# Rearranged beat plan for the attention-output transposes and the V projection in beats 4 to 6 of the PixArt block

A Trainium2 kernel in Tile, reviewed for correctness before it was run.

## The reference

~~~python
import numpy as np
import jax
import jax.numpy as jnp
def _softmax(x, axis=-1):
    return jax.nn.softmax(x, axis=axis)
def _gelu(x):
    return jax.nn.gelu(x, approximate=True)
def _silu(x):
    return jax.nn.silu(x)
def _sigmoid(x):
    return jax.nn.sigmoid(x)
def _layernorm(x, axis=-1, eps=1e-05):
    m = jnp.mean(x, axis=axis, keepdims=True)
    v = jnp.var(x, axis=axis, keepdims=True)
    return (x - m) / jnp.sqrt(v + eps)
def _scatter_add(tgt, idx, src, axis=0):
    return tgt.at[idx].add(src)
def _segment_sum(src, seg, n):
    return jax.ops.segment_sum(src, seg, n)
kernel_name = 'mk_pixart_seq_d1_seqx_r4_5fe24f'
def setup_inputs(seed: int=0):
    np.random.seed(seed)
    _w = jnp.asarray
    def _rec_inputs():
        import jax
        import jax.numpy as jnp
        _rk = jax.random.key(seed)
        x = -0.0002928 + 1 * jax.random.normal(jax.random.fold_in(_rk, 1), (16, 256, 256), jnp.float32)
        _lenS = 256 - jax.random.randint(jax.random.fold_in(_rk, 7), (16,), 0, max(1, 256 // 4) + 1, jnp.int32)
        _lenS2 = 256 - jax.random.randint(jax.random.fold_in(_rk, 8), (16,), 0, max(1, 256 // 4) + 1, jnp.int32)
        cond_1024 = 0.0061147 + 1.02565 * jax.random.normal(jax.random.fold_in(_rk, 11), (16, 256), jnp.float32)
        _ctx_1024P = jax.random.normal(jax.random.fold_in(_rk, 12), (16, 16, 256), jnp.float32)
        _ctx_1024c = jax.random.dirichlet(jax.random.fold_in(_rk, 512), 0.3 * jnp.ones((16,), jnp.float32), (16, 256))
        _ctx_1024t = jnp.einsum('bsk,bkd->bsd', _ctx_1024c, _ctx_1024P)
        _ctx_1024t = _ctx_1024t * jax.lax.rsqrt(jnp.mean(jnp.square(_ctx_1024t)) + 1e-12) * 0.953939
        ctx_1024 = -0.00265004 + 0.998804 * (_ctx_1024t + 0.3 * jax.random.normal(jax.random.fold_in(_rk, 612), (16, 256, 256), jnp.float32))
        return (x, cond_1024, ctx_1024)
    x, cond_1024, ctx_1024 = _rec_inputs()
    def _L0_xcond_setup():
        import jax, jax.numpy as jnp
        import numpy as np
        LN_EPS = 1e-06
        def _ln(x):
            mu = jnp.mean(x, axis=-1, keepdims=True)
            var = jnp.var(x, axis=-1, keepdims=True)
            return (x - mu) * jax.lax.rsqrt(var + LN_EPS)
        key = jax.random.key(seed)
        H, NH = (256, 16)
        B, N, S = (4, 256, 77)
        MLP = int(H * 4.0)
        ks = jax.random.split(key, 20)
        s = 1.0 / np.sqrt(H)
        return {'x': jax.random.normal(ks[0], (B, N, H), jnp.float32), 'c': jax.random.normal(ks[1], (B, H), jnp.float32), 'context': jax.random.normal(ks[2], (B, S, H), jnp.float32), 'W_mod': jax.random.normal(ks[3], (H, 6 * H), jnp.float32) * s, 'b_mod': jnp.zeros((6 * H,), jnp.float32), 'W_qkv': jax.random.normal(ks[4], (H, 3 * H), jnp.float32) * s, 'b_qkv': jnp.zeros((3 * H,), jnp.float32), 'W_proj': jax.random.normal(ks[5], (H, H), jnp.float32) * s, 'b_proj': jnp.zeros((H,), jnp.float32), 'W_qc': jax.random.normal(ks[6], (H, H), jnp.float32) * s, 'b_qc': jnp.zeros((H,), jnp.float32), 'W_kvc': jax.random.normal(ks[7], (H, 2 * H), jnp.float32) * s, 'b_kvc': jnp.zeros((2 * H,), jnp.float32), 'W_cproj': jax.random.normal(ks[8], (H, H), jnp.float32) * s, 'b_cproj': jnp.zeros((H,), jnp.float32), 'W_mlp1': jax.random.normal(ks[9], (H, MLP), jnp.float32) * s, 'b_mlp1': jnp.zeros((MLP,), jnp.float32), 'W_mlp2': jax.random.normal(ks[10], (MLP, H), jnp.float32) * (1.0 / np.sqrt(MLP)), 'b_mlp2': jnp.zeros((H,), jnp.float32)}
    _L0_xcond_all = _L0_xcond_setup()
    _L0_xcond_in = {k: v for k, v in _L0_xcond_all.items() if k in ('W_mod', 'b_mod', 'W_qkv', 'b_qkv', 'W_proj', 'b_proj', 'W_qc', 'b_qc', 'W_kvc', 'b_kvc', 'W_cproj', 'b_cproj', 'W_mlp1', 'b_mlp1', 'W_mlp2', 'b_mlp2')}
    del _L0_xcond_all
    return {'x': x, 'cond_1024': cond_1024, 'ctx_1024': ctx_1024, 'L0_xcond_W_mod': _L0_xcond_in['W_mod'], 'L0_xcond_b_mod': _L0_xcond_in['b_mod'], 'L0_xcond_W_qkv': _L0_xcond_in['W_qkv'], 'L0_xcond_b_qkv': _L0_xcond_in['b_qkv'], 'L0_xcond_W_proj': _L0_xcond_in['W_proj'], 'L0_xcond_b_proj': _L0_xcond_in['b_proj'], 'L0_xcond_W_qc': _L0_xcond_in['W_qc'], 'L0_xcond_b_qc': _L0_xcond_in['b_qc'], 'L0_xcond_W_kvc': _L0_xcond_in['W_kvc'], 'L0_xcond_b_kvc': _L0_xcond_in['b_kvc'], 'L0_xcond_W_cproj': _L0_xcond_in['W_cproj'], 'L0_xcond_b_cproj': _L0_xcond_in['b_cproj'], 'L0_xcond_W_mlp1': _L0_xcond_in['W_mlp1'], 'L0_xcond_b_mlp1': _L0_xcond_in['b_mlp1'], 'L0_xcond_W_mlp2': _L0_xcond_in['W_mlp2'], 'L0_xcond_b_mlp2': _L0_xcond_in['b_mlp2']}
def reference(x, cond_1024, ctx_1024, L0_xcond_W_mod, L0_xcond_b_mod, L0_xcond_W_qkv, L0_xcond_b_qkv, L0_xcond_W_proj, L0_xcond_b_proj, L0_xcond_W_qc, L0_xcond_b_qc, L0_xcond_W_kvc, L0_xcond_b_kvc, L0_xcond_W_cproj, L0_xcond_b_cproj, L0_xcond_W_mlp1, L0_xcond_b_mlp1, L0_xcond_W_mlp2, L0_xcond_b_mlp2):
    import jax
    import jax.numpy as jnp
    def _L0_xcond_ref(x, c, context, W_mod, b_mod, W_qkv, b_qkv, W_proj, b_proj, W_qc, b_qc, W_kvc, b_kvc, W_cproj, b_cproj, W_mlp1, b_mlp1, W_mlp2, b_mlp2):
        import jax, jax.numpy as jnp
        import numpy as np
        LN_EPS = 1e-06
        def _ln(x):
            mu = jnp.mean(x, axis=-1, keepdims=True)
            var = jnp.var(x, axis=-1, keepdims=True)
            return (x - mu) * jax.lax.rsqrt(var + LN_EPS)
        B, N, H = x.shape
        NH = 16
        hd = H // NH
        scale = hd ** (-0.5)
        c_proj = jax.nn.silu(c) @ W_mod + b_mod
        shift_a, scale_a, gate_a, shift_m, scale_m, gate_m = jnp.split(c_proj, 6, axis=-1)
        def modulate(t, shift, sc):
            return t * (1 + sc[:, None]) + shift[:, None]
        x_norm = modulate(_ln(x), shift_a, scale_a)
        qkv = x_norm @ W_qkv + b_qkv
        q, k, v = jnp.split(qkv, 3, axis=-1)
        q = q.reshape(B, N, NH, hd).transpose(0, 2, 1, 3)
        k = k.reshape(B, N, NH, hd).transpose(0, 2, 1, 3)
        v = v.reshape(B, N, NH, hd).transpose(0, 2, 1, 3)
        attn_w = jax.nn.softmax(jnp.einsum('bhqd,bhkd->bhqk', q, k) * scale, axis=-1)
        attn_out = jnp.einsum('bhqk,bhkd->bhqd', attn_w, v)
        attn_out = attn_out.transpose(0, 2, 1, 3).reshape(B, N, H)
        attn_out = attn_out @ W_proj + b_proj
        x = x + gate_a[:, None] * attn_out
        S = context.shape[1]
        q_c = _ln(x) @ W_qc + b_qc
        kv_c = _ln(context) @ W_kvc + b_kvc
        k_c, v_c = jnp.split(kv_c, 2, axis=-1)
        q_c = q_c.reshape(B, N, NH, hd).transpose(0, 2, 1, 3)
        k_c = k_c.reshape(B, S, NH, hd).transpose(0, 2, 1, 3)
        v_c = v_c.reshape(B, S, NH, hd).transpose(0, 2, 1, 3)
        c_attn_w = jax.nn.softmax(jnp.einsum('bhqd,bhsd->bhqs', q_c, k_c) * scale, axis=-1)
        c_attn_out = jnp.einsum('bhqs,bhsd->bhqd', c_attn_w, v_c)
        c_attn_out = c_attn_out.transpose(0, 2, 1, 3).reshape(B, N, H)
        c_attn_out = c_attn_out @ W_cproj + b_cproj
        x = x + c_attn_out
        x_norm2 = modulate(_ln(x), shift_m, scale_m)
        h = jax.nn.gelu(x_norm2 @ W_mlp1 + b_mlp1)
        h = h @ W_mlp2 + b_mlp2
        x = x + gate_m[:, None] * h
        return x
    x = _L0_xcond_ref(x, cond_1024, ctx_1024, L0_xcond_W_mod, L0_xcond_b_mod, L0_xcond_W_qkv, L0_xcond_b_qkv, L0_xcond_W_proj, L0_xcond_b_proj, L0_xcond_W_qc, L0_xcond_b_qc, L0_xcond_W_kvc, L0_xcond_b_kvc, L0_xcond_W_cproj, L0_xcond_b_cproj, L0_xcond_W_mlp1, L0_xcond_b_mlp1, L0_xcond_W_mlp2, L0_xcond_b_mlp2)
    return x
_drawn_inputs = setup_inputs
def setup_inputs(seed=0):
    import zlib
    import numpy as np
    out = dict(_drawn_inputs(seed))
    spreads = {'L0_xcond_b_mod': (0.0, 0.1),
     'L0_xcond_b_qkv': (0.0, 0.1),
     'L0_xcond_b_proj': (0.0, 0.1),
     'L0_xcond_b_qc': (0.0, 0.571),
     'L0_xcond_b_kvc': (0.0, 0.1),
     'L0_xcond_b_cproj': (0.0, 0.1),
     'L0_xcond_b_mlp1': (0.0, 0.1),
     'L0_xcond_b_mlp2': (0.0, 0.1)}
    factors = {}
    for name, (base, spread) in spreads.items():
        noise = np.random.default_rng([zlib.crc32(name.encode()), seed]).standard_normal(out[name].shape)
        drawn = base * np.exp(spread * noise) if base else spread * noise
        out[name] = jnp.asarray(drawn.astype(out[name].dtype))
    for name, factor in factors.items():
        out[name] = (out[name] * factor).astype(out[name].dtype)
    return out
~~~

## The kernel before

This version deadlocked:

~~~text
DeadlockException: Deadlock detected!
Tile psT_as0_1121 (needed by I-1122, InstMatmult from kernel.py::40) is waiting for a slot of tag 'tr' of pool 'psum' (bufs=2); all of that tag's slots are held by o_1_1_1102, psm_2_0_1113.
If the tiles on a line above must be live at the same time, raise bufs= for their tag or give some of them another tag.
  line 1108, in kernel: with _tile.TileContext(nc, schedule_with_timeline_sim=True) as tc:
~~~

Parts that the change does not touch are left out, as marked.

~~~python
from collections import defaultdict
from itertools import chain
from contextlib import ExitStack
import concourse.bass as bass
import concourse.tile as tile
from concourse import mybir
from concourse.masks import make_identity
from concourse._compat import with_exitstack
F32 = mybir.dt.float32
F32R = mybir.dt.float32r
AF = mybir.ActivationFunctionType
ALU = mybir.AluOpType
AX = mybir.AxisListType
P = 128
EPS = 1e-6
@with_exitstack
def pixart_block(
    ctx: ExitStack,
    tc: tile.TileContext,
    x, cond, ctxt,
    W_mod, b_mod, W_qkv, W_proj, b_proj, W_qc, W_kvc,
    W_cproj, b_cproj, W_mlp1, W_mlp2, b_mlp2, bias_rows,
    out,
):
    nc = tc.nc
    B, N, H = x.shape
    NH = 16
    HD = H // NH
    SCALE = HD ** -0.5
    NT = N // P
    KC = H // P
    MLP = W_mlp1.shape[1]
    NF = MLP // P
# ... lines 34 to 42 left out
    E_ = {'CUT': 8, 'LN': {'s': 'pool', 'c': 'pool', 'q': 'pool'}, 'ON': (1, 1, 1), 'L0': -16, 'L1': 1, 'S0': -7, 'A0': 0, 'T0': 1, 'S1': 5, 'A1': 7, 'L2': 9, 'T1': 9, 'S2': 32, 'AP': 23, 'DV': (0, 1), 'HP': (1, 0), 'BZ': {}, 'AV': {1: [(1, 2), (1, 3)], 9: [(0, 0), (0, 1)]}, 'AHEAD': (0, 0, 0, 0, 0, 2), 'TW': {(21, 6): 'cb', (23, 5): 'u0', (23, 7): 'u1', (25, 2): 'u2', (27, 3): 'u3', (27, 7): 'h2a', (28, 0): 'l2 h0p u5', (28, 2): 'h1p', (28, 4): 'h3p', (28, 7): 'u4 u6', (29, 0): 'l3d', (29, 1): 'l0', (29, 2): 'l1', (29, 7): 'h5p', (30, 1): 'u7 h6d h7p', (30, 3): 'h4p', (31, 1): 'l4 l6d', (31, 2): 'l5d x2', (31, 4): 'l7', (31, 7): 'b2'}, 'BE': 'G0 av P g0 A1 G1 G2 N1 F7 g1 S0 PF s2 G3 aT aL p2 a2 G4 x3 b3 S1 S2 T2 C r0 G5 S3 G6 S4 s3 CF x4 F8 g2 G7 S5 F9 p3 S6 G8 a3 r1 G9 F10 G10 T3 g3 b4 S7 s4 F11 S8 S9 F12 G11 p4 a4 F13 r2 S10 G12 x5', 'XP': 1, 'IL': 1, 'MF': 0, 'SH': 4, 'RAMP': 1, 'HA': 1, 'MP': 16, 'W': (7, 1, 0, 0), 'PRE': 'load z0kp silu b12 turn brow L0a z0qp L0b b4 L0d T0t hik scale lok sc1 lg L1a b5 T0h L1b T0l ld2 one0 shift b3 K0a bk hiq lc L1d lp L2a K0m loq K0h T1t K0y0p T1h K0l K0x0 bq hiv K0l0 T1l z1qp K0x1 K0l1 Q0a Q0m K1a K0y1p lov Q0h Q0l Q0x1 K1b Q0l0 bv z1kp V0a Q0l1 Q0x0 Q1a Q1b L2b Q1y0 K1x0 V0b K1l b9 Q0y0p Q0y1p Q1l', 'SL': {(-1, 0): 'L2c ld3 K1l0 K1y1', (-1, 1): 'Q1l0 T2t Q1y1 V1a T2h Q1x0 K1l1 K1x1 T2p', (-1, 2): 'wm V1b Q1x1 z2kp vone', (-1, 3): 'ga K1y0', (-1, 4): 'pb M0 Q1l1 ld4 gs L3a', (-1, 5): 'L3b L3p one1', (-1, 6): 'one2 K2a L3c K2m', (-1, 7): 'z2qp mods cb', (0, 0): 'gm lx sp0', (0, 2): 'sp1 sc2', (0, 3): 'sp3', (0, 6): 'sp2', (1, 4): 'sp4'}}
    PE = InOrder(nc.tensor, True)
    ACT, DVE, POOL, SP = (InOrder(e, True) for e in (nc.scalar, nc.vector, nc.gpsimd, nc.sync))
    const = ctx.enter_context(tc.tile_pool(name="const", bufs=1))
    work = ctx.enter_context(tc.tile_pool(name="work", bufs=2))
    dram = ctx.enter_context(tc.tile_pool(name="dram", bufs=2, space=bass.MemoryType.DRAM))
    psum = ctx.enter_context(tc.tile_pool(name="psum", bufs=2, space=bass.MemoryType.PSUM))
    LONG, SHORT = "gen", "tr"
    ps_turn = [0]
    def ps_gen(name, tag=None):
# ... lines 53 to 56 left out
        return psum.tile([P, 512], F32, tag=tag, name=name, bufs=2)
    wz = const.tile([P, P], F32, name="wz")
    DVE.memset(wz, 0.0)
    ident = const.tile([P, P], F32, name="ident")
    make_identity(nc, ident)
    mhalf = const.tile([P, 2], F32, name="mhalf")
    POOL.memset(mhalf, -0.5)
    big = [const.tile([P, 2, 8, N], F32R, name=f"big{i}") for i in range(3)]
    vts = [const.tile([P, NT, NH, 32], F32, name=f"v{i}") for i in range(3)]
    mxs = [const.tile([P, 160], F32, name=f"mx{i}") for i in range(3)]
    for t_ in mxs:
        POOL.memset(t_, 0.0)
    wself = const.tile([P, 16, H], F32R, name="wself")
    ones = const.tile([8, N], F32, name="ones")
    DVE.memset(ones, 1.0)
    BMOD, BQKV, BQC, BKVC, BM1 = 0, 12, 18, 20, 24
    ct_ = work.tile([B, 2, H], F32, tag="qkh", name="c_sb", bufs=3)
    c_sb, th = ct_[:, 0], ct_[:, 1]
    SP.dma_start(c_sb, cond)
    X = {}
    def tok(ap, b):
        return ap[b].rearrange("(t p) h -> p t h", p=P)
    def load_x(b):
        X[b] = work.tile([P, NT, H], F32, tag="x", name=f"x_{b}", bufs=5)
        SP.dma_start(X[b], tok(x, b))
    brow = const.tile([32, P], F32, name="brow")
    def stage(w_ap, c0, name, tag="pt", bufs=5, t=None, q=SP):
        if t is None:
            t = work.tile([P, KC, H], F32, tag=tag, name=name, bufs=bufs)
# ... lines 86 to 90 left out
    def wtile(name, c):
        return [const.tile([P, KC, c], F32R, name=f"{name}{s}") for s in ("h", "l")]
# ... lines 93 to 95 left out
    cpT = const.tile([P, 12, B], F32, name="cpT")
    bqkv = const.tile([P, 6, B], F32, name="bqkv")
    sc1 = const.tile([P, 2, 2, B], F32, name="sc1")
    bT = const.tile([P, 32], F32, name="bT")
    sT = const.tile([P, KC, B], F32, name="sT")
    cb = const.tile([P, H], F32, name="cb")
    gd = dram.tile([B, 4, H], F32, name="gd", bufs=1)
    cd = dram.tile([1, H], F32, name="cd", bufs=1)
    st = psum.tile([P, 2, 512], F32, tag="st", name="st", bufs=1)
    sp = [psum.tile([P, 512], F32, tag=f"s{r}", name=f"s{r}", bufs=1) for r in range(2)]
# ... lines 106 to 122 left out
    ts = [work.tile([P, 2, KC, H], F32, tag="pt", name=f"wf{i}", bufs=5) for i in range(3)]
    wm0, wm1, wk, wq, wv = (ts[i // 2][:, i % 2] for i in range(5))
    dummy = const.tile([P, 2], F32, name="dummy")
    def f_load():
        X[0] = work.tile([P, NT, H], F32, tag="x", name="x_0", bufs=5)
# ... lines 128 to 163 left out
    def f_loads_g():
        gb = work.tile([B, 2, 2, H], F32, tag="pt", name="gb", bufs=5)
# ... lines 166 to 171 left out
    def f_loads_c():
        cB.extend([const.tile([1, H], F32, name="bc"), stage(W_cproj, 0, "wcp_f", "x1", 7)])
# ... lines 174 to 203 left out
    def f_rows(i):
        w_ap = (W_proj, W_cproj)[i]
        t = turned[4 * i] = work.tile([P, KC, H], F32, tag="x1", name=f"wrow{i}", bufs=7)
# ... lines 207 to 211 left out
    def f_wm():
        wm.extend(stage(W_mod, c * H, f"wmod{c}", "x1", 7) for c in (3, 4))
        gm.append(stage(W_mod, 5 * H, "wmod5", "x1", 7))
        gm.append(work.tile([B, 2, H], F32, tag="x1", name="gB", bufs=7))
# ... lines 216 to 232 left out
    def layernorm(src, name):
        o = Box()
        def stats():
            o.st = work.tile([P, NT, 6], F32, tag="bnst", name=f"st_{name}")
            for t in range(NT):
                DVE.bn_stats(o.st[:, t], src()[:, t])
        def rstd(power=True):
            o.mv = work.tile([P, NT, 2], F32, tag="bnmv", name=f"mv_{name}")
            for t in range(NT):
                DVE.bn_aggr(o.mv[:, t], o.st[:, t])
            o.rs = work.tile([P, NT], F32, tag="rstd", name=f"rs_{name}")
# ... lines 244 to 248 left out
        def apply(eng=E_['LN'].get(name[0])):
            o.xn = work.tile([P, NT, H], F32, tag="xn", name=f"xn_{name}", bufs=3)
# ... lines 251 to 258 left out
        def shift():
            o.nb = work.tile([P, NT], F32, tag="nb", name=f"nb_{name}")
# ... lines 261 to 267 left out
    HALF = 0.53
    def after(name):
        gate = PE.nop()
        tc.add_manual_dep(gate.ins, name, mybir.DependencyInfo(
# ... lines 272 to 284 left out
    def transposed(src, name, scale=None, pool=False, bias=None):
# ... lines 286 to 293 left out
        def evac():
            y = o.y = work.tile([P, KC, N], F32, tag="y", name=f"y_{name}", bufs=2)
# ... lines 296 to 301 left out
        def cut():
            hi = work.tile([P, KC, N], F32R, tag="xTh", name=f"xTh_{name}", bufs=5)
            lo = work.tile([P, KC, N], F32R, tag="xTl", name=f"xTl_{name}", bufs=5)
# ... lines 305 to 307 left out
        def high():
            hi = work.tile([P, KC, N], F32R, tag="xTh", name=f"xTh_{name}", bufs=5)
            lo = work.tile([P, KC, N], F32R, tag="xTl", name=f"xTl_{name}", bufs=5)
# ... lines 311 to 325 left out
        def low_pool():
            hi, lo = o.xT
            y = work.tile([P, KC, N], F32, tag="y", name=f"y_{name}", bufs=2)
# ... lines 329 to 387 left out
    def to_stack(W, src, bias, dst, which, name):
# ... lines 389 to 399 left out
        def high():
            o.hi = work.tile([P, KC, N], F32R, tag="qkh", name=f"h_{name}", bufs=3)
            for f in range(KC):
                ACT.activation(o.hi[:, f], o.ps[:, f * N:(f + 1) * N], AF.Identity, bias=bias[f])
        def low():
            o.lo = work.tile([P, KC, N], F32R, tag="qkl", name=f"l_{name}", bufs=3)
# ... lines 406 to 408 left out
        def low_pool():
            o.lo = work.tile([P, KC, N], F32R, tag="qkl", name=f"l_{name}", bufs=3)
            y = work.tile([P, KC, N], F32, tag="A", name=f"y_{name}", bufs=1)
# ... lines 412 to 445 left out
    G = {}
    X2d = dram.tile([B, N, H], F32, name="x2d", bufs=1)
    def load(u):
# ... lines 449 to 452 left out
        else:
            u.ct = work.tile([P, NT, H], F32, tag="c", name=f"c_{u.b}")
# ... lines 455 to 457 left out
    def build_pre(u):
        b = u.b
        u.mx = mxs[u.n % 3]
        if u.kind == "s":
            ln = layernorm(lambda: X[b], f"s{b}")
            u.ln = [ln]
            T = transposed(lambda: ln.xn, f"s{b}", [sc1[:, 0, f, b:b + 1] for f in range(KC)])
# ... lines 465 to 468 left out
        else:
            lc = layernorm(lambda: u.ct, f"c{b}")
            lx = layernorm(lambda: X1[b], f"q{b}")
            u.ln = [lc, lx]
            Tc = transposed(lambda: lc.xn, f"c{b}", pool=True)
            Tx = transposed(lambda: lx.xn, f"q{b}", pool=True)
            u.T = [Tc, Tx]
# ... lines 476 to 478 left out
    def build_post(u):
        b, name = u.b, f"{u.kind}{u.b}"
        W = Wp if u.kind == "s" else Wcp
        o = Box()
        def begin():
            if u.kind == "c":
                return
            G[b] = work.tile([P, 2, H], F32, tag="g", name=f"g_{b}", bufs=3)
            SP.dma_start(G[b].rearrange("p a h -> p (a h)"),
                         gd[b, 0:2].rearrange("a h -> (a h)").partition_broadcast(P))
        def gate():
            if u.kind == "c":
                return
            o.xg = work.tile([P, NT, H], F32, tag="x1", name=f"xg_{b}", bufs=7)
# ... lines 493 to 500 left out
        def norm(hf):
            if hf == 0:
                o.A = work.tile([P, NT, H], F32, tag="A", name=f"A_{name}", bufs=1)
            pv = o.ps.rearrange("p (t g c) -> p t g c", t=NT, g=8)
            rc = work.tile([P, NT, 8, 1], F32, tag="rc", name=f"rc{hf}_{name}")
            DVE.reciprocal(rc, pv[:, :, :, HD:HD + 1])
            A = o.A[:, :, P * hf:P * hf + P].rearrange("p t (g i) -> p t g i", g=8)
# ... lines 508 to 518 left out
        def end():
            t1 = work.tile([P, NT, H], F32, tag="t1", name=f"t1_{name}")
            o.t1 = t1
            ACT.copy(t1.rearrange("p t h -> p (t h)"), o.ps)
        def add():
# ... lines 524 to 528 left out
            else:
                POOL.tensor_tensor(t1, t1, X1[b], ALU.add)
                o.out = t1
        def store():
            if u.kind == "c":
                SP.dma_start(tok(X2d, b), o.out)
        def finish():
            o.out = work.tile([P, NT, H], F32, tag="t1", name=f"t1_{name}")
            DVE.tensor_tensor(o.out.rearrange("p t h -> p (t h)"), o.ps,
                              X1[b].rearrange("p t h -> p (t h)"), ALU.add)
            store()
        o.finish = finish
        o.W, o.src, o.tok, o.name = W, aT, True, f"P_{name}"
        o.aT, o.begin, o.gate, o.turn, o.norm, o.proj, o.end, o.add, o.store = aT, begin, gate, turn, norm, proj, end, add, store
        u.post, o.halves, o.n = o, halves, u.n
    def heads(g):
# ... lines 545 to 577 left out
    def m_send(u, hf):
        m = work.tile([P, P], F32R, tag="m", name=f"m_{u.n}_{hf}", bufs=1)
# ... lines 580 to 590 left out
    def exp(u, pair, st):
        u.pt[pair] = work.tile([P, 2, NT, N], F32, tag="pt", name=f"pt_{u.n}_{pair}", bufs=5)
# ... lines 593 to 625 left out
    def av_keep(u, i):
        if i % 2 == 0:
            u.oT.append(work.tile([P, 2, N], F32, tag="oT", name=f"oT_{u.n}_{i}"))
# ... lines 629 to 635 left out
    OCOST = 0.91
# ... lines 637 to 650 left out
    M = {}
    def mlp_load(b):
# ... lines 653 to 655 left out
        m.xt = work.tile([P, NT, H], F32, tag="x" if b > 1 else "c", name=f"x2_{b}", bufs=5 if b > 1 else 2)
# ... lines 657 to 665 left out
    def mlp_gates(b):
        m = M[b]
        m.g = work.tile([P, 2, H], F32, tag="g", name=f"gm_{b}", bufs=3)
        SP.dma_start(m.g.rearrange("p a h -> p (a h)"),
                     gd[b, 2:4].rearrange("a h -> (a h)").partition_broadcast(P))
    def mlp_residual(b):
        m = M[b]
        m.xg = work.tile([P, NT, H], F32, tag="x1", name=f"xmg_{b}", bufs=7)
        DVE.tensor_tensor(m.xg, m.xt, bc_t(m.g[:, 1]), ALU.add)
    def mlp_T(b):
# ... lines 676 to 681 left out
        y = work.tile([P, KC, N], F32, tag="y", name=f"xTf_m{b}", bufs=2)
# ... lines 683 to 694 left out
    TURN = 6
    def mlp_turn(b):
        m = M[b]
        m.z = work.tile([P, 4, KC, NT * 32], F32, tag="xn", name=f"z_{b}", bufs=3)
        m.y = work.tile([P, 4, KC, NT * 32], F32, tag="y", name=f"yT_{b}", bufs=2)
# ... lines 700 to 715 left out
    NCH = NF // 2
# ... lines 717 to 720 left out
        M[b].h[c] = ph
    def to_hidden(b, c, src, park):
        o = Box()
        o.W, o.src, o.tok, o.name = [w[:, :, c * 2 * P:(c + 1) * 2 * P] for w in W1], src, False, f"h_{b}_{c}"
        def keep():
            kept = park() if callable(park) else park
            for j in range(2):
                f = BM1 + 2 * c + j
                ACT.activation(kept[:, j], o.ps[:, j * N:(j + 1) * N], AF.Identity, bias=bT[:, f:f + 1])
            M[b].h[c] = kept
            M[b].kept.append(c)
        o.high = o.keep = keep
        o.low = o.send_high = o.send_low = lambda: None
        return o
    def ahead_of_mlp(n, b):
        u = Box()
        u.n, u.kind, u.b = n, "m", b
        m = M[b] = M.get(b) or Box()
        if not hasattr(m, "h"):
            m.h, m.hT, m.kept = {}, {}, []
        return u
    def mlp_gelu(b, c):
        ph = M[b].h.pop(c)
        homes = (("pt", 5), ("qkh", 3), ("qkl", 3))
        if b == 0 and c:
            homes = (("x1", 7),) + (homes[1:] if c < 3 else (("xTh", 5), ("xTl", 5)))
        hf, hh, hl = [work.tile([P, 2, N], t, tag=tag, name=f"{n}_{b}_{c}", bufs=bufs)
                      for n, t, (tag, bufs) in zip(("hf", "hh", "hl"), (F32, F32R, F32R), homes)]
        for dst in (hf, hh):
            if c in M[b].kept:
                ACT.activation(dst, ph, AF.Gelu_apprx_tanh)
                continue
            for j in range(2):
                f = BM1 + 2 * c + j
                src, to = ph[:, j], dst[:, j]
                if b >= TURN:
                    src = src.rearrange("p (a t c) -> p a t c", a=4, t=NT)
                    to = to.rearrange("p (t a c) -> p a t c", a=4, t=NT)
                ACT.activation(to, src, AF.Gelu_apprx_tanh, bias=bT[:, f:f + 1])
        POOL.tensor_tensor(hl, hf, hh, ALU.subtract)
        M[b].hT[c] = (hh, hl)
    def mlp_second(b, c):
        m = M[b]
        hT = m.hT.pop(c)
        if c == 0:
            m.po = [side((st, sp)[b % 2], t)[:, :H] for t in range(NT)]
        done = c == NCH - 1
        if done:
            t1 = work.tile([P, NT, H], F32, tag="t1", name=f"mt_{b}")
            y = work.tile([P, NT, H], F32, tag="x1", name=f"y_{b}", bufs=7)
        for t in range(NT):
            mm3_tok(m.po[t], hT, t, [W2[0][:, 2 * c:2 * c + 2], W2[1][:, 2 * c:2 * c + 2]],
                    kn=2, start=(c == 0), stop=done)
            if done and b == B - 1:
                DVE.tensor_tensor(t1[:, t], m.po[t], m.g[:, 0], ALU.mult)
                DVE.tensor_tensor(y[:, t], m.xg[:, t], t1[:, t], ALU.add)
                SP.dma_start(tok(out, b)[:, t], y[:, t])
        if done and b < B - 1:
            for t in range(NT):
                DVE.tensor_tensor(t1[:, t], m.po[t], m.g[:, 0], ALU.mult)
            DVE.tensor_tensor(y, m.xg, t1, ALU.add)
            SP.dma_start(tok(out, b), y)
    W1 = [wself[:, 8 * i:8 * i + 8].rearrange("p (k c) h -> p k (c h)", k=KC) for i in range(2)]
    W2 = [big[2][:, 0], big[2][:, 1]]
    wf = {}
    steps = {"x": mlp_load, "b": mlp_bias, "s": mlp_stats, "p": lambda b: M[b].ln.pow(), "a": mlp_apply,
             "r": mlp_residual, "g": mlp_gates, "T": mlp_T, "F": lambda j: mlp_first(j // NCH, j % NCH),
             "G": lambda j: mlp_gelu(j // NCH, j % NCH), "S": lambda j: mlp_second(j // NCH, j % NCH)}
    def tail_word(w):
        if w == "cb":
            SP.dma_start(cb, cd[0].partition_broadcast(P))
            return
        c, j = w[0], int(w[1:].rstrip("dpa"))
        if c in steps:
            steps[c](j)
            return
        if c == "u":
            if j < 4:
                wf[j] = stage(W_mlp1, j * H, f"w1_{j}", "x")
            else:
                wf[j] = work.tile([P, 2, H], F32, tag="x", name=f"w2_{j}", bufs=5)
                SP.dma_start(wf[j], W_mlp2[(j - 4) * H:(j - 3) * H].rearrange("(k p) c -> p k c", p=P))
            return
        hi, lo = [(w1[:, :, j * H:(j + 1) * H] if j < 4 else w2[:, 2 * j - 8:2 * j - 6]) for w1, w2 in zip(W1, W2)]
        if c == "h":
            {"d": DVE.tensor_copy, "p": POOL.tensor_copy, "a": ACT.copy}[w[2]](hi, wf[j])
        else:
            (DVE if w[2:] == "d" else POOL).tensor_tensor(lo, wf[j], hi, ALU.subtract)
    for u in units:
        build_pre(u)
        build_post(u)
    at = defaultdict(list)
    u0, u1 = units[:2]
    def one_rows(i):
        for par in range(2):
            SP.dma_start(big[i][par * 64 + 63:par * 64 + 64, 1].bitcast(F32), ones)
    u2 = units[2]
    word = {}
    for n, v in (("0", u0), ("1", u1), ("2", u2)):
        for c in "KQV":
            o = getattr(v, c)
            for k, f in zip("abc", o.steps):
                word[c + n + k] = f
        for k, f in zip("abc", v.ln[0].steps):
            word["L" + n + k] = f
        word["L" + n + "d"] = lambda v=v: v.ln[0].steps[2]("dve")
        word["L" + n + "e"] = lambda v=v: v.ln[0].steps[2]("act")
        word["T" + n + "a"] = lambda v=v: (v.T[0].turn(), v.T[0].high())
        word["T" + n + "b"] = v.T[0].low
    for n, v in (("0", u0), ("1", u1), ("2", u2)):
        word["T" + n + "t"], word["T" + n + "h"], word["T" + n + "l"] = v.T[0].parts
        word["T" + n + "p"] = v.T[0].low_pool
        for c in "KQ":
            o = getattr(v, c)
            word[c + n + "l"] = o.parts[2]
            word[c + n + "m"], word[c + n + "h"] = o.third, o.high
            word[c + n + "p"] = o.low_pool
            for f in range(KC):
                for q, k in enumerate("xyl"):
                    word[f"{c}{n}{k}{f}"] = lambda o=o, q=q, f=f: o.send(f, q)
                    word[f"{c}{n}{k}{f}p"] = lambda o=o, q=q, f=f: o.send(f, q, POOL)
            word[c + n + "s"] = lambda o=o: [o.send(f, q) for f in range(KC) for q in range(3)]
    for n in range(2):
        for i in range(16):
            word[f"s{n}.{i}"] = lambda n=n, i=i: in_turn(s_tile(units[n], i // 4, i // 2 % 2, i % 2))
        for h in range(2):
            word[f"m{n}.{h}"] = lambda n=n, h=h: m_part(units[n], h)
    for n in range(3):
        word[f"one{n}"] = lambda n=n: one_rows(n)
    for n in range(3):
        for h, c in enumerate("qk"):
            for e, q in (("", DVE), ("p", POOL)):
                word[f"z{n}{c}{e}"] = lambda n=n, h=h, q=q: q.memset(big[n][:, h].bitcast(F32), 0.0)
    for n in range(40):
        word[f"b{n}"] = lambda n=n: busy(n, sp[0])
        word[f"d{n}"] = lambda n=n: busy(n, ps_gen("ps_warm", SHORT))
        word[f"c{n}"] = lambda n=n: busy(n, st[:, 1])
    for n in (2, 3, 4):
        word[f"ld{n}"] = lambda n=n: load(units[n])
    u3 = units[3]
    for k, f in zip("abpc", (u3.ln[0].steps[0], lambda: u3.ln[0].steps[1](False), u3.ln[0].pow, u3.ln[0].steps[2])):
        word["L3" + k] = f
    word["M0"] = lambda: m_part(u0, 0)
    for i in range(5):
        word[f"sp{i}"] = lambda i=i: f_split(i)
    word["vone"] = lambda: [POOL.memset(v[:, :, :, HD:], 1.0) for v in vts]
    for n, f in (("load", f_load), ("silu", f_silu), ("turn", f_turn), ("brow", f_brow),
                 ("scale", f_scale), ("sc1", f_sc1), ("shift", f_shift),
                 ("lg", f_loads_g), ("lp", f_loads_p), ("lc", f_loads_c), ("lx", f_loads_x),
                 ("ga", f_ga), ("pb", f_pb), ("gs", f_gs), ("cb", f_cb),
                 ("wm", f_wm), ("mods", f_mods), ("sc2", f_sc2), ("gm", f_gm)):
        word[n] = f
    for i in range(3):
        for n, f in (("b", f_b), ("hi", f_hi), ("lo", f_lo)):
            word[n + "qkv"[i]] = lambda f=f, i=i: f(i)
    for w in E_['PRE'].split():
        word[w]()
    for p, ws in E_['SL'].items():
        at[p] += [word[w] for w in ws.split()]
    ACT.on, POOL.on, SP.on = E_['ON']
    tail = []
    for i in range(3):
        b = i if i < 2 else 0
        u = ahead_of_mlp(nu + i, b)
        u.T, u.ln = [], []
        if i < 2:
            u.ln = [layernorm(lambda b=b: M[b].xt, f"m{b}")]
            u.T = [transposed(lambda u=u: u.ln[0].xn, f"m{b}", [sc1[:, 1, f, b:b + 1] for f in range(KC)],
                              bias=[cpT[:, 6 + f, b:b + 1] for f in range(KC)])]
            M[b].src = u.T[0]
        places = (("g", 3), ("g", 3), ("x1", 7)), (("x1", 7), 0, 1), (None,)
        def park(i, c):
            tag = places[i][c]
            if isinstance(tag, tuple):
                return lambda: work.tile([P, 2, N], F32, tag=tag[0], name=f"hk_{i}_{c}", bufs=tag[1])
            return tag if tag is None else vts[2].rearrange("p t (a h) i -> p t a (h i)", a=2)[:, tag]
        u.K = to_hidden(b, 0 if i < 2 else 3, M[b].src, park(i, 0))
        if i < 2:
            u.Q, u.V = to_hidden(b, 1, M[b].src, park(i, 1)), to_hidden(b, 2, M[b].src, park(i, 2))
        tail.append(u)
    def unit(n):
        return units[n] if 0 <= n < nu else None
    def later_unit(n):
        return tail[n - nu] if nu <= n < nu + len(tail) else unit(n)
    def visit(n, k, home=sp):
        v, e = unit(n + 1), k
        s = t = none
        if v:
            s = [s_tile(v, e // 2, par, e % 2, par, home) for par in range(2)]
        if n >= 0:
            bank = sp if n == nu - 1 and k % 2 else st
            t = [t_part(units[n], k, par, bank) for par in range(2)]
            later.append(lambda: exp(units[n], k, bank))
        return s, t
    none = (), ()
    PLAN = [
        ("kh", "s t m1", "m1 t s", "m1s kH E add gate kl"),
        ("c1", "s t O3 Q6", "t P2 s P7 O3", "L1 ld kL E k3"),
        ("", "s t Q6 T pe A1 V3", "s t P3 T A1", "hadd E L2 Te Tc c2"),
        ("", "s O0 t V9", "Q5 t s Q7 O0", "E n1 k0"),
        ("qh store", "s t", "s t qH", "E L3 ql qL"),
        ("", "t s O1 a E m0 K6", "t s V4 m0 V4 O1 a", "ae ac m0s e5 lc s1 k1"),
        ("", "s t K1 A0 K5 U E", "V2 t s V2 U A0", "begin e6 Vk Ue s6"),
        ("", "s t O2 P12", "K2 t s K1 K9 O2", "E n0 Uc s7 e7 k2"),
    ]
    lanes = {}
    def beat(n, k):
        if n < 0:
            s, t = visit(n, k, (st, sp)[k % 2])
            beside([s[0]], [s[1]])
            return
        cur, prev, nxt = unit(n), unit(n - 1), unit(n + 1)
        q2, q3, q4 = (v if v and v.n >= m else None
                      for v, m in zip(map(later_unit, (n + 2, n + 3, n + 4)), (1, 2, 3)))
        p1, p2, p3 = (v and v.post for v in map(unit, (n - 1, n - 2, n - 3)))
        whole_p = prev and prev.n == nu - 2
        if p2 and p2.n > nu - 3:
            p2 = None
        if p3 and p3.n > nu - 4:
            p3 = None
        lc = q4 if q4 and q4.kind == "c" else None
        ls = q4 if q4 and q4.kind in ("s", "m") and q4.ln else None
        lx = q3 if q3 and q3.kind == "c" else None
        late = lx and lx.b in (0, B - 2, B - 1)
        early = lc if lc and lc.b not in (0, B - 2, B - 1) else None
        c5 = unit(n + 5)
        ln = lambda v, i: lambda *a: v.ln[i].steps
        on = lambda v, f: f if v else lambda: None
        T1 = lx and (lx.T[1],)
        do = {
            "E": exps, "k3": on(prev, lambda: av_keep(prev, 3)), **{f"k{i}": lambda i=i: av_keep(cur, i) for i in range(3)},
            "kh": on(q2, lambda: q2.K.high()), "kl": on(q2, lambda: q2.K.low()),
            "kH": on(q2, lambda: q2.K.send_high()), "kL": on(q2, lambda: q2.K.send_low()),
            "qh": on(q2 and hasattr(q2, "Q"), lambda: q2.Q.high()), "ql": on(q2 and hasattr(q2, "Q"), lambda: q2.Q.low()),
            "qH": on(q2 and hasattr(q2, "Q"), lambda: q2.Q.send_high()), "qL": on(q2 and hasattr(q2, "Q"), lambda: q2.Q.send_low()),
            "Vk": on(q2 and hasattr(q2, "V"), lambda: q2.V.keep()),
            "m1s": lambda: m_send(cur, 1), "m0s": on(nxt, lambda: m_send(nxt, 0)),
            "Te": on(q3 and q3.T, lambda: q3.T[0].evac()), "Tc": on(q3 and q3.T, lambda: q3.T[0].cut()),
            "Ue": on(lx, lambda: lx.T[1].evac()), "Uc": on(lx, lambda: lx.T[1].cut()),
            "ae": on(p1, lambda: p1.aT.evac()), "ac": on(p1, lambda: p1.aT.cut()),
            "n1": on(p1, lambda: p1.norm(1)), "n0": lambda: cur.post.norm(0),
            "pe": on(p2, lambda: p2.end()), "hadd": on(p2 and (p2.n == nu - 3), lambda: (p2.add(), p2.store())),
            "add": on(p3, lambda: p3.add()), "gate": on(p1, lambda: p1.gate()),
            "store": on(p3, lambda: p3.store()), "begin": lambda: cur.post.begin(),
            "ld": on(ls and n > 0, lambda: load(ls)),
            "lc": on(c5 and c5.kind == "c", lambda: load(c5)),
            "c1": on(lc, lambda: lc.ln[0].steps[0]()),
            "c2": on(lc or ls and ls.kind == "m", lambda: [f() for f in lc.ln[0].steps[1:]] if lc else mlp_bias(ls.b)),
            "s1": on(ls, lambda: ls.ln[0].steps[0]()),
            "s6": on(ls, lambda: ls.ln[0].steps[1]()),
            "s7": on(ls, lambda: ls.ln[0].steps[2]()),
            "e5": on(early, lambda: early.ln[1].steps[0]()),
            "e6": on(early, lambda: early.ln[1].steps[1]()),
            "e7": on(early, lambda: early.ln[1].steps[2]()),
            "L1": on(late, lambda: lx.ln[1].steps[0]()), "L2": on(late, lambda: (lx.ln[1].steps[1](), lx.ln[1].shift())),
            "L3": on(late, lambda: lx.ln[1].steps[2]("act")),
        }
        turn = {
            "m1": lambda: m_halves(cur, 1), "m0": on(nxt, lambda: m_halves(nxt, 0)),
            "T": on(q3 and q3.T, lambda: q3.T[0].halves()),
            "U": on(lx, lambda: lx.T[1].halves()),
            "A1": on(p1, lambda: p1.halves(1)), "A0": lambda: cur.post.halves(0),
            "a": on(p1, lambda: p1.aT.halves()),
            "O3": on(prev, lambda: av_halves(prev, 3)), **{f"O{i}": lambda i=i: av_halves(cur, i) for i in range(3)},
        }
        on_x = {"Q": (q2, "Q"), "V": (q2, "V"), "K": (q3, "K"), "P": (None if whole_p else p1, None)}
        on_y = {"Q": (q2, "Q"), "V": (q2, "V"), "K": (q3, "K"), "P": (p2, None)}
        def piece(word, i, visits, made):
            c, num = word[0], word[1:]
            if word in visits:
                yield from visits[word][i]
            elif word in do:
                do[word]()
            elif c in on_x and num:
                v, f = (on_x, on_y)[i][c]
                if v and (f is None or hasattr(v, f)):
                    key = (v if f is None else getattr(v, f)), i
                    if key not in lanes:
                        lanes[key] = (lane0, lane1)[i](key[0])
                    yield from take(lanes[key], int(num))
                else:
                    yield from [1] * int(num)
            else:
                if word not in made:
                    made[word] = turn[word]() or none
                yield from made[word][i]
        before, x, y, then = PLAN[k]
        for w in before.split():
            do[w]()
        home = sp
        s, t = visit(n, k, home)
        made = {}
        xs, ys = ([piece(w, i, {"s": s, "t": t}, made) for w in (x, y)[i].split()] for i in range(2))
        beside(xs, ys)
        for w in then.split():
            do[w]()
    ps_turn[0] = None
    for n in range(-1, nu):
        ACT.on = E_['ON'][0] or n >= nu - 1
        for k in range(8):
            beat(n, k)
            for f in at[n, k]:
                f()
            for w in E_['TW'].get((n, k), "").split():
                tail_word(w)
    last, o, q = units[-1], units[-1].post, units[-2].post
    chunks = [(b, c) for b in range(B) for c in range(NCH)]
    M[0].h[3] = tail[2].K.ps.rearrange("p (j n) -> p j n", j=2)
    for b in range(2):
        M[b].xT = M[b].src.xT
    done = {
        "av": lambda: av_all(last, 3), "P": lambda: (q.proj(0), q.proj(1)), "PF": q.finish,
        "A1": lambda: o.turn(1), "N1": lambda: o.norm(1), "aT": o.aT.turn, "aL": lambda: (o.aT.high(), o.aT.low_dve()),
        "C": lambda: (o.proj(0), o.proj(1)), "CF": o.finish,
    }
    ACT.on = True
    for w in E_['BE'].split():
        done[w]() if w in done else tail_word(w)
    for i, (b, c) in list(enumerate(chunks))[12:]:
        ACT.on = i < E_['AP']
        by_dma = [d if d < B and d >= TURN else None for d in range(b + 1, b + 4)]
        by_pe = b + 2 if b + 2 < TURN else None
        if c == 0 and by_dma[1]:
            M[by_dma[1]].ln.pow()
        if i + 1 < len(chunks):
            mlp_gelu(*chunks[i + 1])
        if c == 0 and b + 1 < B:
            (mlp_turned if by_dma[0] else mlp_T)(b + 1)
        if c == 0 and by_dma[2]:
            mlp_load(by_dma[2])
        if i + 2 < len(chunks):
            mlp_first(*chunks[i + 2])
        mlp_second(*chunks[i - 1])
        if c == 0 and by_pe:
            mlp_bias(by_pe)
        if c == 1:
            if by_dma[1]:
                mlp_apply(by_dma[1])
                mlp_turn(by_dma[1])
            if b + 1 < B:
                mlp_gates(b + 1)
            if by_pe:
                mlp_stats(by_pe)
        if c == 2:
            if by_pe:
                M[by_pe].ln.pow()
            if by_dma[2]:
                mlp_bias(by_dma[2])
        if c == 3:
            if by_pe:
                mlp_apply(by_pe)
            mlp_residual(b)
            if by_dma[2]:
                mlp_stats(by_dma[2])
    mlp_second(*chunks[-1])
_P = 'L0_xcond_'
_INS = ['x', 'cond_1024', 'ctx_1024'] + [_P + n for n in (
    'W_mod', 'b_mod', 'W_qkv', 'W_proj', 'b_proj', 'W_qc', 'W_kvc',
    'W_cproj', 'b_cproj', 'W_mlp1', 'W_mlp2', 'b_mlp2')] + ['bias_rows']
_OUTS = [((16, 256, 256), 'float32')]
def _layout(inputs):
    import numpy as _np
    def heads_inner(a):
        s = a.shape
        return a.reshape(s[:-1] + (s[-1] // 128, 8, 16)).swapaxes(-1, -2).reshape(s)
    a = {n: _np.asarray(v) for n, v in inputs.items()}
    for n, c in (("qkv", 512), ("qc", 256), ("kvc", 256)):
        for k in ("W_", "b_"):
            k = _P + k + n
            a[k] = _np.concatenate([heads_inner(a[k][..., :c]), a[k][..., c:]], axis=-1)
    a["bias_rows"] = _np.concatenate(
        [a[_P + n].reshape(-1, 128) for n in ("b_mod", "b_qkv", "b_qc", "b_kvc", "b_mlp1")])
    return {n: _np.ascontiguousarray(v) for n, v in ((n, a[n]) for n in _INS)}
def kernel(**inputs):
    import numpy as _np
    import concourse.bacc as _bacc
    import concourse.tile as _tile
    from concourse import mybir as _mybir
    from concourse.bass_utils import run_bass_kernel_spmd as _run
    nc = _bacc.Bacc("TRN2", target_bir_lowering=False, num_devices=1)
    arrays, args = {}, []
    for name, a in _layout(inputs).items():
        arrays[f"in_{name}_dram"] = a
        args.append(nc.dram_tensor(f"in_{name}_dram", a.shape, _mybir.dt.from_np(a.dtype), kind="ExternalInput").ap())
    for i, (shape, dtype) in enumerate(_OUTS):
        dt = _mybir.dt.from_np(_np.dtype(dtype))
        args.append(nc.dram_tensor(f"out_{i}_dram", shape, dt, kind="ExternalOutput").ap())
    with _tile.TileContext(nc, schedule_with_timeline_sim=True) as tc:
        pixart_block(tc, *args)
    r = _run(nc, [arrays], core_ids=[0])
    return r.results[0]["out_0_dram"]
~~~

## The change

The change moves the transposes of the normalised attention output (`a`), with their evacuation and hi/lo split (`ae`, `ac`), from beat 5 of the per-unit plan into beat 4. Beat 5 then opens only the attention product `O1` and the max tile `m0` in the two-slot `tr` tag. The second lane of the V projection is spread over beats 4, 5 and 6, so that one lane always has other work while its partner writes a shared bank. The arithmetic of the block is meant to stay the same.

~~~diff
--- before.py
+++ after.py
@@ -917,11 +917,11 @@
         ("kh", "s t m1", "m1 t s", "m1s kH E add gate kl"),
         ("c1", "s t O3 Q6", "t P2 s P7 O3", "L1 ld kL E k3"),
         ("", "s t Q6 T pe A1 V3", "s t P3 T A1", "hadd E L2 Te Tc c2"),
         ("", "s O0 t V9", "Q5 t s Q7 O0", "E n1 k0"),
-        ("qh store", "s t", "s t qH", "E L3 ql qL"),
-        ("", "t s O1 a E m0 K6", "t s V4 m0 V4 O1 a", "ae ac m0s e5 lc s1 k1"),
-        ("", "s t K1 A0 K5 U E", "V2 t s V2 U A0", "begin e6 Vk Ue s6"),
+        ("qh store", "s t a", "s t V3 qH a", "E L3 ql ae ac qL"),
+        ("", "t s O1 E m0 K6", "t s V4 m0 V3 O1", "m0s k1 e5 lc s1"),
+        ("", "s t K1 A0 K5 U E", "V2 t s U A0", "begin e6 Vk Ue s6"),
         ("", "s t O2 P12", "K2 t s K1 K9 O2", "E n0 Uc s7 e7 k2"),
     ]
     lanes = {}
     def beat(n, k):
~~~

## The check

The check is the build for the chip, then a run in the instruction-level simulator with its race detector on. The run must end, and the outputs must be finite and agree with the reference within bounds. The ways it can end:

A. it passes
B. a data race: two accesses to the same memory (SBUF, PSUM or DRAM) that nothing orders, a PSUM bank conflict among them
C. a semaphore race: a wait that different increments can meet, or an increment or clear that is not ordered with a wait and can change what the wait sees
D. deadlock or hang: instructions wait on each other for ever, whether the build finds the cycle, the simulator stops, or the run times out
E. NaN or inf turns up in an output or on the way
F. wrong values: finite, but they differ from the reference by more than the check allows
G. a read of memory that was never written or still holds another tile's data, or an access out of bounds
H. the build refuses the kernel: no space, an operand or instruction that the hardware rules do not allow, or a check of the builder such as low-precision accumulation
I. the chip stops the program with an error

## The review, before the run

The hidden helpers (`beside`, `take`, `halves`, `evac`) are judged by how the plan uses them. All engines go through `InOrder`. A slot wait is therefore safe when every reader of the old tile is emitted before the first write of the new one.

**`tr` slots (2).** The old beat 5 opened `O1`, `m0` and `a`, and lane x's `a` came before lane y's half of `O1`. That made three live tiles, which matches the message. The new cycle is:
- Beat 0: `m1`, freed by `m1s`. One live.
- Beat 1: `O3`, freed by `k3`. One live.
- Beat 2: `T` and `A1`; `Te` frees `T`. Two live.
- Beat 3: `A1` until `n1`, plus `O0` until `k0`. Two live.
- Beat 4: `a`. Both earlier tiles are closed by "E n1 k0"; `ae` closes this one in the same beat. One live.
- Beat 5: `O1` and `m0`, closed by "m0s k1 e5 lc s1". Two live.
- Beat 6: `A0` and `U`; `Ue` frees `U`. Two live.
- Beat 7: `A0` until `n0`, plus `O2` until `k2`. Two live.

The peak is two, so no wait on this tag points forward.

**`gen` slots (2).** V is first written in beat 2 by lane x, after `pe` releases P. The move changes only lane y. Q is released by `ql` in beat 4, before K's first write in beat 5. Pairs Q+V, V+K, K+P and P+Q never exceed two.

**Data order for `a`.** It reads `o.A`, written by `n0` in the previous unit's beat 7 and by `n1` at the end of beat 3. Both precede beat 4. `ae` and `ac` follow both lanes, and the first user of the result is `P12` in beat 7. Tag `A` (bufs=1) is freed earlier than before.

**Lane counts.** V in x is 3+9=12. V in y is now 3+4+3+2=12; it was 4+4+2+2. `Vk` follows the last `V2`. Lane x finishes V in beat 3, so lane y still only continues the accumulation.

**Other tags.** `y` (2) is allocated in the same order, each tile read by its split before the next is needed. `xTh`/`xTl` hold about three of five at `ac`, counting the tail units. When lane x emits `E` in beat 5, pairs 2, 3 and 4 are live and pair 5 is new, four of five `pt`. Lane y has already issued `t s`, so the exp reads finished scores.

**Edge trips.** For n=0, p1 is None; `a` becomes `none`, and `ae`/`ac` become no-ops. For n=31, `whole_p` leaves P to the tail, which uses the split made at (31,4). From n=0 on, no `TW` or `SL` word near beat 4 visibly takes a `tr` slot; `sp4` at (1,4) is a weight split after the beat.

**Least trusted place: two lanes writing one PSUM bank.** The PSUM page of the Trainium skill says different row tiles must not write one bank and quadrant at the same time. Taking about 2.1 units for a set of transposes (4 × `HALF`), beat 4 has `a` in x over [0, 2.1] and in y over [3, 5.1], which is clear. In beat 5, if `O1` is eight pieces of 0.91, x ends at 7.3 and y starts at 7 plus the cost of `m0`, so they barely clear. At n=31 `m0` is absent and the estimate touches.

In beat 6 without `U` (lx None), y reaches `A0` at about 2 while x runs it over [1, 3.1]. Removing the second `V2` caused this. The writes should be to disjoint columns from one in-order engine, so values should not change. It is a concern for the chip, and a smaller one for a race detector that compares unordered accesses.

**Shapes, dtypes, numerics.** No operand, tile or constant changes. `qH` still follows `qh`, and `qL` follows `ql`.

Chances: A 0.80, B 0.06, C 0.01, D 0.07, E 0.01, F 0.03, G 0.01, H 0.005, I 0.005.

Forecast: A.

## The result

The version failed with a data race.

~~~text
PsumBankConflict: PSUM bank conflict (core 0): PE WRITE(psA0_s0_800) and the earlier PE WRITE(psA0_s0_800) both use PSUM bank 4, partitions 0-31, and nothing orders them: the earlier instruction is PE instruction #358 and engine PE is only synchronized with PE instructions through #345. PSUM collision: two Tensor Engine matmuls from different row tiles (stationary operands at SBUF partitions 0 and 64, tiling mode 64x128) write the same PSUM bank quadrant (partitions 0-127 and 0-127) without ordering. The PE array runs different row tiles of one tiling mode concurrently; on trn2 this is NRT error 1004 (PSUM_COLLISION) at 4 or more fp32 columns per matmul and silently wrong sums at 1-2 columns. Order the two with a semaphore wait, or put them on different banks. (neuron-cc's scheduler fences such pairs, in a pass concourse does not run; Tile serializes the accesses to each PSUM bank.)
Prior Instruction I-804 :  PE Matmult wait:S[Activation_49]>=42 out=[dt.float32@psA0_s0_800_set+128:[[512, 128], [1, 64]]] in=[dt.float32@ident_68_set:[[128, 64], [1, 64]], dt.float32@oT_0_0_702_set+256:[[512, 64], [1, 128]]] start_tensor_calc=True stop_tensor_calc=True is_transpose=True tile_size=(64, 128) tile_position=(0, 0) 
Current Instruction I-805 :  PE Matmult out=[dt.float32@psA0_s0_800_set+64:[[512, 128], [1, 64]]] in=[dt.float32@ident_68_set+8256:[[128, 64], [1, 64]], dt.float32@oT_0_0_702_set+32768:[[512, 64], [1, 128]]] start_tensor_calc=True stop_tensor_calc=True is_transpose=True tile_size=(64, 128) tile_position=(64, 0) 
~~~

## The repair

A later version passed the same check. Against the failing version:

~~~diff
--- before.py
+++ after.py
@@ -913,20 +913,20 @@
             later.append(lambda: exp(units[n], k, bank))
         return s, t
     none = (), ()
     PLAN = [
         ("kh", "s t m1", "m1 t s", "m1s kH E add gate kl"),
         ("c1", "s t O3 Q6", "t P2 s P7 O3", "L1 ld kL E k3"),
         ("", "s t Q6 T pe A1 V3", "s t P3 T A1", "hadd E L2 Te Tc c2"),
         ("", "s O0 t V9", "Q5 t s Q7 O0", "E n1 k0"),
         ("qh store", "s t a", "s t V3 qH a", "E L3 ql ae ac qL"),
-        ("", "t s O1 E m0 K6", "t s V4 m0 V3 O1", "m0s k1 e5 lc s1"),
-        ("", "s t K1 A0 K5 U E", "V2 t s U A0", "begin e6 Vk Ue s6"),
+        ("", "s O1 t E m0 K6", "t s V4 m0 V2 O1", "m0s k1 e5 lc s1"),
+        ("", "s t A0 K6 U E", "s t V3 U A0", "begin e6 Vk Ue s6"),
         ("", "s t O2 P12", "K2 t s K1 K9 O2", "E n0 Uc s7 e7 k2"),
     ]
     lanes = {}
     def beat(n, k):
         if n < 0:
             s, t = visit(n, k, (st, sp)[k % 2])
             beside([s[0]], [s[1]])
             return
         cur, prev, nxt = unit(n), unit(n - 1), unit(n + 1)
~~~

## Why

**The fault.** It is in beat 6 of `PLAN`, in this row of the failing version:

`("", "s t K1 A0 K5 U E", "V2 t s U A0", "begin e6 Vk Ue s6")`

`A0` is split between the two lanes. The tool shows both halves writing one tile, `psA0_s0_800`, in PSUM bank 4. I-804 transposes rows from partition 0 of `oT_0_0` (tile position (0, 0)) into columns 128 to 191. I-805 transposes rows from partition 64 (tile position (64, 0)) into columns 64 to 127. Both write all 128 partitions. The columns are disjoint, but the rule goes by bank and quadrant. I-805 carries no wait, and PE is synchronised only through #345 while the earlier write is #358.

**The arithmetic.** The tile is `s0`'s, so this is n=0. Both lanes do one `s` and one `t` before `A0`, so those costs cancel if they are equal in the two lanes. Count one unit per K or V piece, as `yield from [1] * int(num)` does. The transposes are 64 columns each and the bank has 512, which gives four per lane. Taking `HALF = 0.53` as the cost of each, a set takes 2.12.

- With `U` absent, lane x has `K1` first and runs `A0` over [1, 3.12].
- Lane y has `V2` first and starts `A0` at 2.

Lane x's second transpose ends at 2.06, after lane y became ready at 2. An x piece at column 128 followed at once by a y piece at column 64 is what the tool prints.

`U` is empty when `lx` is None. The list of units is left out. However, `add` for unit 0 comes at n=3, and the cross unit of batch 0 needs that result at `L1`, so units[3] is very likely not a cross unit. With `U` present, lane y would start `A0` at 4.12 and clear lane x.

The row before the change read `"V2 t s V2 U A0"`. It put lane y at 4, after lane x's 3.12. The change took out the second `V2`, which was the spacing. The earlier version deadlocked, so its spacing never reached this check.

**The repair.** The beat 6 row removes the overlap:

`("", "s t A0 K6 U E", "s t V3 U A0", "begin e6 Vk Ue s6")`

Lane x starts `A0` at 0 and ends at 2.12. Lane y starts at 3 without `U`, later with it. Moving K behind `A0` and giving lane y `V3` each add one unit of distance.

The beat 5 edit keeps the count. Lane y's V pieces become 3+4+2+3 = 12 where they were 3+4+3+2, and lane x's K pieces stay at 6+6. Moving `O1` before `t` in lane x restores distance there after lane y lost a V piece. Beat 5 comes before beat 6 at n=0 and the first report was in beat 6. Whether that edit is needed on other trips is therefore not settled. Writing lane y's `t s` as `s t` does not change when it reaches `A0`. The beat 4 row, with `a` moved into it, is untouched and passed.

The diff silences no check, and the later version passed the same one. The diff changes only the distance between the lanes and adds no wait, so whatever orders the two halves is in code that was there already.

**Not settled.** The code that orders one lane's writes before the other's, once they no longer interleave, is printed only in part: `after` begins with `PE.nop()` and `tc.add_manual_dep`, but the end of that call and its callers lie in lines that are left out. No later conflict is shown, because the run ended at the first one.

## On a chip

Very likely harmful. The PSUM page of the Trainium skill records that two Tensor Engine writes from different row tiles of one tiling mode into one bank and quadrant raise error 1004 at four or more fp32 columns per matmul, and these transposes write 64. This version was not run on a chip.

## The review in hindsight

The review found the fault and chose another letter. It wrote "y reaches `A0` at about 2 while x runs it over [1, 3.1]" and "Removing the second `V2` caused this", which is the place and the cause.

The step that went wrong is the dismissal: "The writes should be to disjoint columns from one in-order engine, so values should not change." That answers a question about values, while the rule it had stated in the paragraph before is about bank and quadrant between row tiles. Neither disjoint columns nor issue order on one engine satisfies that rule. B was left at 0.06.

It also did not ask which trip has no `U`. The line `lx = q3 if q3 and q3.kind == "c" else None`, with the `add` of unit 0 only at n=3, points to n=0, the first full trip, so the overlap is not a rare edge.

Its slot count for `tr` held: this version got past the build and the deadlock did not return.

## What to carry to other kernels

When two row tiles of the Tensor Engine in one tiling mode share a PSUM bank and quadrant, check what makes one tile's writes to it end before the other's begin, such as a semaphore wait; disjoint columns, a single issuing engine or an estimated gap do not order them. In a schedule held apart by filler work, a move of filler can make the writes interleave, so recompute each shared bank's interval in both lanes. Do it for the trips where optional work is absent, the first trip included. An overlap found in that way is a forecast of a bank conflict, not a side remark.
